# A change to a kernel

A Trainium2 kernel in Tile for eight cores. Each change is traced through the code before it is run; then its result is given, and at the end why.

## The inputs

From the reference program:

~~~python
kernel_name = 'mk_xattn_ffn_d1_seqx_r4_f50d2b'
~~~

The reference program's inputs, by name, type and shape, before any split over the cores:

~~~text
x: bfloat16 [8, 256, 512]
ctx_2048: bfloat16 [8, 256, 512]
mask_Bx1x2048_fk1: bfloat16 [8, 1, 512]
L0_xattn_Wq: bfloat16 [256, 256]
L0_xattn_bq: bfloat16 [256]
L0_xattn_Wk: bfloat16 [256, 256]
L0_xattn_bk: bfloat16 [256]
L0_xattn_Wv: bfloat16 [256, 256]
L0_xattn_bv: bfloat16 [256]
L0_ffn_gate_w: bfloat16 [8, 512]
L0_ffn_w1: bfloat16 [8, 704, 512]
L0_ffn_w2: bfloat16 [8, 512, 352]
~~~

## The kernel

This version passes the check below.

~~~python
from collections import deque
import numpy as np
import ml_dtypes
from concourse import bass, mybir
F32 = mybir.dt.float32
F32R = mybir.dt.float32r
BF = mybir.dt.bfloat16
I32 = mybir.dt.int32
AF = mybir.ActivationFunctionType
ALU = mybir.AluOpType
AX = mybir.AxisListType
NE = 8
CAP = 56
IOFF = (0, 128, 224)
def input_shard_spec():
    ax = ("core_a", "core_b", "hbm")
    return {"x": (ax, None, None), "ctx_2048": (ax, None, None), "mask_Bx1x2048_fk1": (ax, None, None)}
def kernel(tc, ins, outs):
    nc = tc.nc
    V, A, G, T = nc.vector, nc.scalar, nc.gpsimd, nc.tensor
    x, ctx, mask = ins["x"], ins["ctx_2048"], ins["mask_Bx1x2048_fk1"]
    Wq, Wk, Wv = ins["L0_xattn_Wq"], ins["L0_xattn_Wk"], ins["L0_xattn_Wv"]
    bq, bk, bv = ins["L0_xattn_bq"], ins["L0_xattn_bk"], ins["L0_xattn_bv"]
    gw, w1, w2 = ins["L0_ffn_gate_w"], ins["L0_ffn_w1"], ins["L0_ffn_w2"]
    out = outs[0]
    cst = np.zeros((128, 128 + 128 + CAP), np.float32)
    cst[:, 0:128] = np.eye(128)
    cst[:, 128:256] = np.triu(np.ones((128, 128)), 1)
    cst[:, 256:] = np.arange(1, CAP + 1)[None, :]
    cst_d = nc.inline_tensor(cst.astype(ml_dtypes.bfloat16), name="c_bf")
    cf = np.zeros((128, 140), np.float32)
    cf[:, 0:128] = np.eye(128)
    cf[:, 132:140] = np.arange(128)[:, None] // 16 == np.arange(8)[None, :]
    cf[:, 128:132] = (np.arange(128)[:, None] // 16) % 4 == np.arange(4)[None, :]
    cf_d = nc.inline_tensor(cf, name="c_f32")
    with (
        tc.sbuf_pool(name="const", bufs=1) as cp,
        tc.sbuf_pool(name="work", bufs=2) as wp,
        tc.sbuf_pool(name="ffn", bufs=3) as fp,
        tc.psum_pool(name="ps_av", bufs=1) as ps_av,
        tc.psum_pool(name="ps_m", bufs=1) as ps_m,
        tc.psum_pool(name="ps_gu", bufs=2) as ps_gu,
        tc.manual_schedule(engines={mybir.EngineType.PE, mybir.EngineType.Activation, mybir.EngineType.DVE, mybir.EngineType.Pool}),
    ):
        ep_open = tc.sbuf_pool(name="exp", bufs=14)
        ep = ep_open.__enter__()
        sc_open = tc.psum_pool(name="ps_sc", bufs=2)
        ps_sc = sc_open.__enter__()
        ps_l = None
        def ct(shape, dt, name):
            return cp.tile(shape, dt, name=name)
        cs = ct([128, 2, 512], BF, "cs")
        xs = ct([128, 2, 512], BF, "xs")
        nc.sync.dma_start(out=xs[:, 0, :], in_=x[0, 0:128, :])
        nc.scalar.dma_start(out=xs[:, 1, :], in_=x[0, 128:256, :])
        nc.scalar.dma_start(out=cs[:], in_=ctx[0].rearrange("(k p) t -> p k t", p=128))
        wT = {}
        for nm, w in (("k", Wk), ("q", Wq), ("v", Wv)):
            wT[nm] = ct([128, 2, 256], BF, "wT" + nm)
            nc.sync.dma_start_transpose(out=wT[nm][:], in_=w[:, :])
        junk = ct([128, 256], BF, "junk")
        V.memset(junk[:], 0.0)
        gws = ct([8, 512], BF, "gws")
        bb = ct([128, 2, 2], BF, "bb")
        mT = ct([128, 4], BF, "mT")
        cfs = ct([128, 140], F32, "cfs")
        with nc.allow_non_contiguous_dma("tiny"):
            nc.gpsimd.dma_start(out=bb[:, 1, :], in_=bk.rearrange("(k p) -> p k", p=128))
            nc.gpsimd.dma_start(out=bb[:, 0, :], in_=bq.rearrange("(k p) -> p k", p=128))
        nc.gpsimd.dma_start(out=cfs[:], in_=cf_d[:, :])
        with nc.allow_non_contiguous_dma("tiny"):
            nc.gpsimd.dma_start(out=mT[:], in_=mask[0].rearrange("o (k p) -> p (o k)", p=128))
        nc.scalar.dma_start(out=gws[:], in_=gw[:, :])
        ident32, hm, hm8 = cfs[:, 0:128], cfs[:, 128:132], cfs[:, 132:140]
        bvB = ct([128, 256], BF, "bvB")
        nc.gpsimd.dma_start(out=bvB[:], in_=bv.rearrange("(o c) -> o c", o=1).broadcast_to([128, 256]))
        cb = ct([128, 256 + CAP], BF, "cb")
        nc.gpsimd.dma_start(out=cb[:], in_=cst_d[:, :])
        ident, utri, iota1 = cb[:, 0:128], cb[:, 128:256], cb[:, 256 : 256 + CAP]
        ident32r = ct([128, 128], F32R, "ident32r")
        xT = ct([128, 4, 256], BF, "xT")
        nc.sync.dma_start_transpose(out=xT[:], in_=x[0])
        w1f = w1.rearrange("e o h -> (e o) h")
        w2f = w2.rearrange("e h i -> (e h) i")
        w1A = ct([128, 4, 4, 1408], BF, "w1A")
        w1P = [w1A[:, p] for p in range(4)]
        w2A = ct([128, 4, 3, 1024], BF, "w2A")
        w2P = [w2A[:, p] for p in range(4)]
        for p in range(4):
            nc.sync.dma_start_transpose(out=w1P[p], in_=w1f[1408 * p : 1408 * p + 1408, :])
            nc.sync.dma_start_transpose(out=w2P[p][:, 0:2, :], in_=w2f[1024 * p : 1024 * p + 1024, 0:256])
            nc.sync.dma_start_transpose(out=w2P[p][:, 2:3, :], in_=w2f[1024 * p : 1024 * p + 1024, 224:352])
        wps = ps_av.tile([128, 512], F32, name="wps", tag="av")
        for _ in range(18):
            T.matmul(wps[:, 0:256], lhsT=junk[:, 0:128], rhs=junk[:], start=True, stop=True)
        tw = ct([1, 1], F32, "tw")
        V.memset(tw[:], 1.0)
        tw2 = ct([1, 1], F32, "tw2")
        A.activation(out=tw2[:], in_=tw[:], func=AF.Exp)
        mhalf = ct([128, 2], F32, "mhalf")
        V.memset(mhalf[:], -0.5)
        vaug = ct([128, 4, 16, 32], BF, "vaug")
        V.memset(vaug[:, 0:2], 0.0)
        st = ct([128, 2, 6], F32, "st")
        mv = ct([128, 2, 2], F32, "mv")
        for k in range(2):
            V.bn_stats(out=st[:, k, :], in_=xs[:, k, :])
        for k in range(2):
            V.bn_aggr(out=mv[:, k, :], in_=st[:, k, :])
        rs = ct([128, 2], F32, "rs")
        V.tensor_scalar_add(out=rs[:], in0=mv[:, :, 1], scalar1=1e-5)
        G.tensor_tensor(out=rs[:], in0=rs[:], in1=mhalf[:], op=ALU.pow)
        G.memset(vaug[:, 2:4, :, 17:32], 0.0)
        xn = ct([128, 2, 512], BF, "xn")
        for k in range(2):
            V.tensor_scalar(out=xn[:, k, :], in0=xs[:, k, :], scalar1=mv[:, k, 0:1], scalar2=rs[:, k : k + 1],
                            op0=ALU.subtract, op1=ALU.mult)
        bcol = ct([128, 2, 2], F32, "bcol")
        V.tensor_copy(out=bcol[:], in_=bb[:])
        bm0 = ct([128, 1], F32, "bm0")
        V.tensor_tensor(out=bm0[:], in0=bcol[:, 0, 0:1], in1=hm[:, 0:1], op=ALU.mult)
        def pad_rows(p):
            G.memset(w2P[p][0:32, 2, :], 0.0)
        kT = [ct([128, 512], BF, f"kT{b}") for b in range(2)]
        qf = [None, ct([128, 512], BF, "qf")]
        qz = [[ct([128, 512], BF, f"qz{b}_{j}") for j in range(4)] for b in range(2)]
        qps = []
        def project(b, i):
            nm, src = (("q", xn), ("k", cs))[i]
            ps = ps_gu.tile([128, 512], F32, name="proj", tag="gu")
            for k in range(2):
                T.matmul(ps[:], lhsT=wT[nm][:, k, 128 * b : 128 * b + 128], rhs=src[:, k, :], start=(k == 0), stop=(k == 1))
            bc = bcol[:, i, b : b + 1]
            if i:
                if b == 0:
                    A.activation(out=kT[b][:], in_=ps[:], func=AF.Identity, bias=bc)
                else:
                    V.tensor_scalar_add(out=kT[b][:], in0=ps[:], scalar1=bc)
            elif b == 0:
                A.activation(out=qz[b][0][:, 0:256], in_=ps[:, 0:256], func=AF.Identity, bias=bm0[:], scale=hm[:, 0:1])
                V.tensor_scalar(out=qz[b][0][:, 256:], in0=ps[:, 256:], scalar1=bc, scalar2=hm[:, 0:1], op0=ALU.add, op1=ALU.mult)
                qps.append(ps)
            else:
                V.tensor_scalar_add(out=qf[b][:], in0=ps[:], scalar1=bc)
        def split_heads(b, j):
            if b:
                V.tensor_scalar(out=qz[b][j][:], in0=qf[b][:], scalar1=hm[:, j : j + 1], scalar2=None, op0=ALU.mult)
            else:
                V.tensor_scalar(out=qz[b][j][:], in0=qps[0][:], scalar1=bcol[:, 0, 0:1], scalar2=hm[:, j : j + 1], op0=ALU.add, op1=ALU.mult)
        project(0, 1)
        project(0, 0)
        wps2 = ps_m.tile([128, 512], F32, name="wps2", tag="m")
        for _ in range(10):
            T.matmul(wps2[:, 0:256], lhsT=junk[:, 0:128], rhs=junk[:], start=True, stop=True)
        split_heads(0, 1)
        mTf = ct([128, 4], F32, "mTf")
        V.tensor_copy(out=mTf[:], in_=mT[:])
        V.tensor_copy(out=ident32r[:], in_=ident32)
        bvm = ct([128, 4, 256], BF, "bvm")
        def make_v(s):
            ps = (ps_m, ps_gu)[s % 2].tile([128, 512], F32, name="vps", tag=("m", "gu")[s % 2])
            V.tensor_scalar(out=bvm[:, s, :], in0=bvB[:], scalar1=mTf[:, s : s + 1], scalar2=None, op0=ALU.mult)
            G.tensor_copy(out=vaug[:, s, :, 16:17], in_=mT[:, s : s + 1].unsqueeze(1).broadcast_to([128, 16, 1]))
            for k in range(2):
                T.matmul(ps[:, 0:256], lhsT=cs[:, k, 128 * s : 128 * s + 128], rhs=wT["v"][:, k, :], start=(k == 0), stop=(k == 1))
            V.scalar_tensor_tensor(out=vaug[:, s, :, 0:16], in0=ps[:, 0:256].rearrange("p (h d) -> p h d", d=16),
                                   scalar=mTf[:, s : s + 1],
                                   in1=bvm[:, s, :].rearrange("p (h d) -> p h d", d=16), op0=ALU.mult, op1=ALU.add)
        es = {}
        def score(k, pr):
            g, s = divmod(k, 4)
            b, j = g // 2, 2 * (g % 2) + pr
            sc = ps_sc.tile([128, 2, 512], F32, name="sc", tag="sc")
            for i in range(2):
                T.matmul(sc[:, i, :], lhsT=kT[b][64 * i : 64 * i + 64, 128 * s : 128 * s + 128],
                         rhs=qz[b][j][64 * i : 64 * i + 64, :], start=True, stop=True)
            e = ep.tile([128, 2, 512], BF, name="e", tag="e")
            A.activation(out=e[:], in_=sc[:], func=AF.Exp, scale=0.25)
            es[k, pr] = e
        xTr = ct([128, 4, 256], F32R, "xTr")
        at = [ct([128, 4, 128], F32R, f"at{p}") for p in range(2)]
        dens = ct([128, 4, 4, 4], F32, "dens")
        avs = {}
        def attend(k):
            g, s = divmod(k, 4)
            b, u = divmod(g, 2)
            if s == 0:
                avs[g] = ps_av.tile([128, 512], F32, name="av", tag="av")
            av = avs[g]
            for pr in range(2):
                for i in range(2):
                    o = 32 * (2 * i + pr)
                    T.matmul(av[o : o + 32, :], lhsT=vaug[:, s, 8 * b + 2 * u + pr + 4 * i, :], rhs=es[k, pr][:, i, :],
                             start=(s == 0), stop=(s == 3))
            if s == 3:
                ao = wp.tile([128, 512], F32R, name="ao")
                if calm[0]:
                    A.copy(out=ao[:], in_=av[:])
                else:
                    V.tensor_copy(out=ao[:], in_=av[:])
                avs[g] = ao
        def turn(g):
            b, u = divmod(g, 2)
            ao = avs[g]
            tp = ps_av.tile([128, 512], F32, name="tp", tag="av")
            for t in range(4):
                T.transpose(tp[:, 128 * t : 128 * t + 128].bitcast(F32R), ao[:, 128 * t : 128 * t + 128], ident32r[:])
            dn = dens[:, g]
            V.reciprocal(out=dn, in_=tp[:].rearrange("p (t j d) -> p t j d", t=4, j=4)[:, :, :, 16])
            rd = wp.tile([128, 4, 4], F32, name="rd")
            V.scalar_tensor_tensor(out=rd[:], in0=dn, scalar=1e30, in1=mTf[:].unsqueeze(2).broadcast_to([128, 4, 4]), op0=ALU.min, op1=ALU.mult)
            tv = tp[:].rearrange("p (m r d) -> p m r d", m=8, r=2)[:, :, :, 0:16]
            own = at[b][:].rearrange("p t (i c) -> p (t i) c", i=2)[:, :, 32 * u : 32 * u + 32]
            V.tensor_tensor(out=own.rearrange("p m (r d) -> p m r d", r=2), in0=tv,
                            in1=rd[:].rearrange("p t (i r) -> p (t i) r", i=2).unsqueeze(3).broadcast_to([128, 8, 2, 16]), op=ALU.mult)
        gT = ct([128, 4, 8], F32R, "gT")
        gc = ct([8, 512], F32, "gc")
        def make_gate():
            G.tensor_copy(out=xTr[:], in_=xT[:])
            gst = ct([8, 6], F32, "gst")
            gmv = ct([8, 2], F32, "gmv")
            V.bn_stats(out=gst[:], in_=gws[:])
            V.bn_aggr(out=gmv[:], in_=gst[:])
            V.tensor_scalar(out=gc[:], in0=gws[:], scalar1=gmv[:, 0:1], scalar2=None, op0=ALU.subtract)
        def turn_gate():
            gps = ps_m.tile([128, 512], F32, name="gps", tag="m")
            for k in range(4):
                T.transpose(gps[:, 8 * k : 8 * k + 8], gc[:, 128 * k : 128 * k + 128], ident32[0:8, 0:8])
            V.tensor_copy(out=gT[:], in_=gps[:, 0:32].rearrange("p (k e) -> p k e", k=4))
        lgx = ct([128, 2, 8], F32, "lgx")
        def gate_x(p):
            ps = ps_gu.tile([128, 512], F32, name="lgx", tag="gu")
            for k in range(4):
                T.matmul(ps[:, 0:8], lhsT=xTr[:, k, 128 * p : 128 * p + 128], rhs=gT[:, k, :], start=(k == 0), stop=(k == 3))
            V.tensor_copy(out=lgx[:, p, :], in_=ps[:, 0:8])
        ovf = ct([128, 2, 8], BF, "ovf")
        ones = ct([128, 128], BF, "ones")
        G.memset(ones[:], 1.0)
        bad = ct([1, 16], F32, "bad")
        bads = ct([1, 8, 16], F32, "bads")
        alarm = ct([1, 1], I32, "alarm")
        NC = 80
        group = [list(range(8))]
        told = []
        def check():
            good = ct([128, NC], BF, "good")
            hi = ct([128, 64], BF, "hi")
            dn = dens[:].rearrange("p a b c -> p (a b c)")
            G.tensor_scalar(out=hi[:], in0=dn, scalar1=1e18, scalar2=None, op0=ALU.is_le)
            G.tensor_scalar(out=good[:, 0:64], in0=dn, scalar1=1e-18, scalar2=None, op0=ALU.is_ge)
            G.tensor_tensor(out=good[:, 0:64], in0=good[:, 0:64], in1=hi[:], op=ALU.mult)
            G.tensor_scalar(out=good[:, 64:80], in0=ovf[:].rearrange("p a e -> p (a e)"), scalar1=float(CAP), scalar2=None, op0=ALU.is_le)
            told.append(good)
        def tell():
            good = told.pop()
            tot = ps_av.tile([128, 512], F32, name="tot", tag="av")
            T.matmul(tot[:, 0:NC], lhsT=ones[:], rhs=good[:], start=True, stop=True)
            cnt = ct([1, 1], F32, "cnt")
            V.reduce_sum(out=cnt[:], in_=tot[0:1, 0:NC], axis=AX.X)
            V.tensor_scalar(out=bad[:], in0=cnt[:].broadcast_to([1, 16]), scalar1=128.0 * NC - 0.5, scalar2=None, op0=ALU.is_lt)
            told.append(tc.collective(replica_groups=group, shared_outs=[bads[:]], sems=1))
            cc = told[0].__enter__()
            told.append(cc)
            told.append(cc.remote_dma_broadcast_einops(bads[:], bad[:], remote_sem=cc.sems[0], repeat="R p f -> S p R f"))
        def heard():
            block, cc, inc = told
            cc.wait_inc(cc.sems[0], inc, acquire=[bads[:]])
            block.__exit__(None, None, None)
            V.reduce_max(out=alarm[:], in_=bads[:].rearrange("p r f -> p (r f)"), axis=AX.X)
        def alarm_flag():
            return nc.values_load(alarm[0:1, 0:1], min_val=0, max_val=1)
        every = [[ct([128, 8, 256], BF, f"every{p}{h}") for h in range(2)] for p in range(2)]
        def ship(p, h, zz):
            e = every[p][h]
            with tc.collective(replica_groups=group, shared_outs=[e[:]], sems=1) as cc:
                inc = cc.remote_dma_broadcast_einops(e[:], zz, remote_sem=cc.sems[0], repeat="R p f -> S p R f")
                cc.wait_inc(cc.sems[0], inc, acquire=[e[:]])
            nc.sync.dma_start(out=out[:, 128 * p : 128 * p + 128, 256 * h : 256 * h + 256].rearrange("r p f -> p r f"), in_=e[:])
        def redo(flag):
            ep_open.__exit__(None, None, None)
            rp_open = tc.sbuf_pool(name="redo", bufs=1)
            rp = rp_open.__enter__()
            def rt(shape, dt, name):
                return rp.tile(shape, dt, name=name)
            with tc.If(flag > 0):
                mk = rt([128, 512], F32, "mk")
                off = rt([128, 512], F32, "off")
                mps = ps_l.tile([128, 512], F32, name="mps", tag="l")
                for c in range(4):
                    T.matmul(mps[:, 128 * c : 128 * c + 128], lhsT=mT[:, c : c + 1].broadcast_to([128, 128]), rhs=ident, start=True, stop=True)
                V.tensor_copy(out=mk[:], in_=mps[:])
                V.tensor_scalar(out=off[:], in0=mk[:], scalar1=-1.0, scalar2=1e6, op0=ALU.add, op1=ALU.mult)
                atf = rt([128, 2, 4, 128], F32R, "atf")
                qs = rt([128, 2, 512], BF, "qs")
                ks = rt([128, 2, 512], BF, "ks")
                for b in range(2):
                    V.tensor_copy(out=ks[:, b, :], in_=kT[b][:])
                    V.tensor_copy(out=qs[:, b, :], in_=qz[b][0][:])
                    for j in range(1, 4):
                        V.tensor_tensor(out=qs[:, b, :], in0=qs[:, b, :], in1=qz[b][j][:], op=ALU.add)
                with tc.For_i(0, 2) as b:
                    with tc.For_i(0, 8) as h:
                        qh = rp.tile([128, 512], BF, name="qh")
                        V.tensor_scalar(out=qh[:], in0=qs[:, bass.ds(b, 1), :].rearrange("p o t -> p (o t)"),
                                        scalar1=hm8[:, bass.ds(h, 1)], scalar2=None, op0=ALU.mult)
                        for t in range(4):
                            ss = ps_l.tile([128, 512], F32, name="ss", tag="l")
                            T.matmul(ss[:], lhsT=qh[:, 128 * t : 128 * t + 128], rhs=ks[:, bass.ds(b, 1), :].rearrange("p o t -> p (o t)"),
                                     start=True, stop=True)
                            d = rp.tile([128, 512], F32, name="d")
                            V.scalar_tensor_tensor(out=d[:], in0=ss[:], scalar=0.25, in1=mk[:], op0=ALU.mult, op1=ALU.mult)
                            V.tensor_tensor(out=d[:], in0=d[:], in1=off[:], op=ALU.add)
                            top = rp.tile([128, 1], F32, name="top")
                            V.reduce_max(out=top[:], in_=d[:], axis=AX.X)
                            V.tensor_scalar(out=top[:], in0=top[:], scalar1=-1.0, scalar2=None, op0=ALU.mult)
                            ex = rp.tile([128, 512], BF, name="ex")
                            A.activation(out=ex[:], in_=d[:], func=AF.Exp, bias=top[:])
                            ept = ps_l.tile([128, 512], F32, name="ept", tag="l")[:, :].bitcast(BF)
                            for c in range(4):
                                T.transpose(ept[:, 128 * c : 128 * c + 128], ex[:, 128 * c : 128 * c + 128], ident)
                            exT = rp.tile([128, 4, 128], BF, name="exT")
                            V.tensor_copy(out=exT[:], in_=ept[:, 0:512].rearrange("p (c t) -> p c t", c=4))
                            avf = ps_l.tile([128, 512], F32, name="avf", tag="l")
                            for c in range(4):
                                T.matmul(avf[:, 0:32], lhsT=exT[:, c, :], rhs=vaug[:, c, bass.ds(8 * b + h, 1), :].rearrange("p o d -> p (o d)"),
                                         start=(c == 0), stop=(c == 3))
                            rf = rp.tile([128, 1], F32, name="rf")
                            V.tensor_scalar_max(out=rf[:], in0=avf[:, 16:17], scalar1=1e-30)
                            V.reciprocal(out=rf[:], in_=rf[:])
                            V.tensor_scalar(out=atf[:, bass.ds(b, 1), t, bass.ds(16 * h, 16)].rearrange("p o d -> p (o d)"), in0=avf[:, 0:16],
                                            scalar1=rf[:], scalar2=mTf[:, t : t + 1], op0=ALU.mult, op1=ALU.mult)
                zf = rt([128, 2, 512], F32, "zf")
                cwf = rt([128, 2, 8], F32, "cwf")
                xbT = rt([128, 2, 4, 128], BF, "xbT")
                for p in range(2):
                    lf = ps_l.tile([128, 512], F32, name="lf", tag="l")
                    yf = ps_l.tile([128, 512], F32, name="yf", tag="l")
                    for k in range(4):
                        T.matmul(lf[:, 0:8], lhsT=xTr[:, k, 128 * p : 128 * p + 128], rhs=gT[:, k, :], start=(k == 0), stop=False)
                    for k in range(4):
                        T.matmul(lf[:, 0:8], lhsT=atf[:, p, k, :], rhs=gT[:, k, :], start=False, stop=(k == 3))
                    for k in range(4):
                        T.transpose(yf[:, 128 * k : 128 * k + 128].bitcast(F32R), atf[:, p, k, :], ident32r[:])
                    lgf = rp.tile([128, 8], F32, name="lgf")
                    V.tensor_copy(out=lgf[:], in_=lf[:, 0:8])
                    mf = rp.tile([128, 8], F32, name="mf")
                    V.max(out=mf[:], in_=lgf[:])
                    sf = rp.tile([128, 8], F32, name="sf")
                    V.tensor_scalar(out=sf[:], in0=lgf[:], scalar1=mf[:, 1:2], scalar2=None, op0=ALU.is_ge)
                    V.tensor_tensor(out=zf[:, p, :], in0=yf[:], in1=xs[:, p, :], op=ALU.add)
                    bsf = rp.tile([128, 6], F32, name="bsf")
                    bmf = rp.tile([128, 2], F32, name="bmf")
                    V.bn_stats(out=bsf[:], in_=zf[:, p, :])
                    V.bn_aggr(out=bmf[:], in_=bsf[:])
                    r = rp.tile([128, 1], F32, name="rsf")
                    V.tensor_scalar_add(out=r[:], in0=bmf[:, 1:2], scalar1=1e-5)
                    G.tensor_tensor(out=r[:], in0=r[:], in1=mhalf[:, 0:1], op=ALU.pow)
                    nf = rp.tile([128, 1], F32, name="nf")
                    V.tensor_scalar(out=nf[:], in0=mf[:, 0:1], scalar1=r[:], scalar2=-1.0, op0=ALU.mult, op1=ALU.mult)
                    cf_ = cwf[:, p, :]
                    A.activation(out=cf_, in_=lgf[:], func=AF.Exp, bias=nf[:], scale=r[:])
                    V.tensor_tensor(out=cf_, in0=cf_, in1=sf[:], op=ALU.mult)
                    uf = rp.tile([128, 1], F32, name="uf")
                    V.reduce_sum(out=uf[:], in_=cf_, axis=AX.X)
                    V.reciprocal(out=uf[:], in_=uf[:])
                    V.tensor_scalar(out=cf_, in0=cf_, scalar1=uf[:], scalar2=0.5, op0=ALU.mult, op1=ALU.mult)
                    xf = rp.tile([128, 512], BF, name="xf")
                    V.tensor_scalar(out=xf[:], in0=zf[:, p, :], scalar1=bmf[:, 0:1], scalar2=r[:], op0=ALU.subtract, op1=ALU.mult)
                    xp = ps_l.tile([128, 512], F32, name="xp", tag="l")[:, :].bitcast(BF)
                    for k in range(4):
                        T.transpose(xp[:, 128 * k : 128 * k + 128], xf[:, 128 * k : 128 * k + 128], ident)
                    V.tensor_copy(out=xbT[:, p], in_=xp[:, 0:512].rearrange("p (k t) -> p k t", k=4))
                with tc.For_i(0, 4) as q:
                    with tc.For_i(0, 2) as p:
                        with tc.For_i(0, 2) as ee:
                            gf = [ps_l.tile([128, 512], F32, name=f"gf{h}", tag="l") for h in range(2)]
                            for h in range(2):
                                for k in range(4):
                                    T.matmul(gf[h][:, 0:352], lhsT=xbT[:, bass.ds(p, 1), k, :].rearrange("p o t -> p (o t)"),
                                             rhs=w1A[:, bass.ds(q, 1), k, bass.ds(704 * ee + 352 * h, 352)].rearrange("p o t -> p (o t)"), start=(k == 0), stop=(k == 3))
                            tf = rp.tile([128, 352], F32, name="tf")
                            A.activation(out=tf[:], in_=gf[0][:, 0:352], func=AF.Tanh, scale=0.5)
                            V.scalar_tensor_tensor(out=tf[:], in0=tf[:], scalar=1.0, in1=gf[0][:, 0:352], op0=ALU.add, op1=ALU.mult)
                            af = rp.tile([128, 352], BF, name="af")
                            V.tensor_tensor(out=af[:], in0=tf[:], in1=gf[1][:, 0:352], op=ALU.mult)
                            ap = ps_l.tile([128, 512], F32, name="ap", tag="l")[:, :].bitcast(BF)
                            for i in range(3):
                                T.transpose(ap[:, 128 * i : 128 * i + 128], af[:, IOFF[i] : IOFF[i] + 128], ident)
                            aT = rp.tile([128, 3, 128], BF, name="aT")
                            V.tensor_copy(out=aT[:], in_=ap[:, 0:384].rearrange("p (i t) -> p i t", i=3))
                            yq = ps_l.tile([128, 512], F32, name="yq", tag="l")
                            for i in range(3):
                                T.matmul(yq[:], lhsT=aT[:, i, :], rhs=w2A[:, bass.ds(q, 1), i, bass.ds(512 * ee, 512)].rearrange("p o t -> p (o t)"), start=(i == 0), stop=(i == 2))
                            zs = zf[:, bass.ds(p, 1), :].rearrange("p o t -> p (o t)")
                            V.scalar_tensor_tensor(out=zs, in0=yq[:], scalar=cwf[:, bass.ds(p, 1), bass.ds(ee + 2 * q, 1)].rearrange("p o t -> p (o t)"),
                                                   in1=zs, op0=ALU.mult, op1=ALU.add)
                zb = rt([128, 2, 512], BF, "zb")
                V.tensor_copy(out=zb[:], in_=zf[:])
                for p in range(2):
                    for h in range(2):
                        ship(p, h, zb[:, p, 256 * h : 256 * h + 256])
            rp_open.__exit__(None, None, None)
        later = []
        flag = []
        calm = [False]
        def settle():
            todo = later[:]
            later.clear()
            for f in todo:
                f()
        def ffn(p):
            late = p == 1
            cyc = [0]
            def bank(name):
                if not late:
                    return ps_m.tile([128, 512], F32, name=name, tag="m")[:, :]
                if name not in ("yp", "op", "tps"):
                    return ps_l.tile([128, 512], F32, name=name, tag="l")[:, :]
                cyc[0] += 1
                if cyc[0] % 2:
                    return ps_av.tile([128, 512], F32, name=name, tag="av")[:, :]
                return ps_m.tile([128, 512], F32, name=name, tag="m")[:, :]
            def gu_bank():
                if late:
                    return ps_l.tile([128, 2, 256], F32, name="gu2", tag="l")[:, :, :]
                cyc[0] += 1
                if calm[0] and cyc[0] % 2 == 0:
                    return ps_l.tile([128, 2, 256], F32, name="gu2", tag="l")[:, :, :]
                return ps_gu.tile([128, 2, 256], F32, name="gu", tag="gu")[:, :, :]
            small = bank if late else (lambda name: ps_gu.tile([128, 512], F32, name=name, tag="gu")[:, :])
            yps = bank("yps")
            T.matmul(yps, lhsT=ident, rhs=xs[:, p, :], start=True, stop=False)
            yield 0.26, 1.0 if late else 0.9
            lg = wp.tile([128, 8], F32, name="lg")
            mx = wp.tile([128, 8], F32, name="mx")
            sel = wp.tile([128, 8], BF, name="sel")
            bst = wp.tile([128, 6], F32, name="bst")
            bmv = wp.tile([128, 2], F32, name="bmv")
            r = wp.tile([128, 1], F32, name="r")
            def logits():
                lps = small("lps")
                for k in range(4):
                    T.matmul(lps[:, 0:8], lhsT=at[p][:, k, :], rhs=gT[:, k, :], start=(k == 0), stop=(k == 3))
                return lps
            def pick(lps):
                V.tensor_tensor(out=lg[:], in0=lps[:, 0:8], in1=lgx[:, p, :], op=ALU.add)
                V.max(out=mx[:], in_=lg[:])
                V.tensor_scalar(out=sel[:], in0=lg[:], scalar1=mx[:, 1:2], scalar2=None, op0=ALU.is_ge)
            def rows():
                for k in range(4):
                    T.matmul(yps[:, 128 * k : 128 * k + 128], lhsT=at[p][:, k, :], rhs=ident32r[:], start=False, stop=(k == 3))
            def norm():
                V.bn_stats(out=bst[:], in_=yps)
                V.bn_aggr(out=bmv[:], in_=bst[:])
                V.tensor_scalar_add(out=r[:], in0=bmv[:, 1:2], scalar1=1e-5)
                G.tensor_tensor(out=r[:], in0=r[:], in1=mhalf[:, 0:1], op=ALU.pow)
            if late:
                rows()
                lps = logits()
                norm()
                pick(lps)
            else:
                lps = logits()
                rows()
                pick(lps)
                norm()
            y1 = wp.tile([128, 512], F32, name="y1")
            xb = wp.tile([128, 512], BF, name="xb")
            if late:
                A.copy(out=y1[:], in_=yps)
            yield 0.7, 0.9
            cps = small("cum")
            T.matmul(cps[:, 0:8], lhsT=utri, rhs=sel[:], start=True, stop=True)
            posm = ovf[:, p, :]
            V.scalar_tensor_tensor(out=posm, in0=cps[:, 0:8], scalar=1.0, in1=sel[:], op0=ALU.add, op1=ALU.mult)
            P = wp.tile([128, 8, CAP], BF, name="P")
            def place(a, b):
                V.tensor_tensor(out=P[:, a:b, :], in0=iota1.unsqueeze(1).broadcast_to([128, b - a, CAP]),
                                in1=posm[:, a:b].unsqueeze(2).broadcast_to([128, b - a, CAP]), op=ALU.is_equal)
            place(0, 4 if late else 2)
            V.tensor_scalar(out=xb[:], in0=y1[:] if late else yps, scalar1=bmv[:, 0:1], scalar2=r[:], op0=ALU.subtract, op1=ALU.mult)
            if not late:
                place(2, 4)
            nm = wp.tile([128, 1], F32, name="nm")
            def rest():
                place(4, 8)
                V.tensor_scalar(out=nm[:], in0=mx[:, 0:1], scalar1=r[:], scalar2=-1.0, op0=ALU.mult, op1=ALU.mult)
                if not late:
                    V.tensor_copy(out=y1[:], in_=yps)
            yield 0.1, 1.7 if not late else 1.2
            xds = {}
            def dispatch(q):
                dps = bank("dps") if late or q > 1 else small("dps")
                for k in range(4):
                    T.matmul(dps[:, 2 * CAP * k : 2 * CAP * (k + 1)], lhsT=xb[:, 128 * k : 128 * k + 128],
                             rhs=P[:, 2 * q : 2 * q + 2, :].rearrange("p e c -> p (e c)"), start=True, stop=True)
                xd = fp.tile([128, 4, 2 * CAP], BF, name=f"xd{p}", bufs=4)
                src = dps[:, 0 : 8 * CAP].rearrange("p (k c) -> p k c", k=4)
                if calm[0]:
                    A.activation(out=xd[:], in_=src, func=AF.Copy)
                else:
                    V.tensor_copy(out=xd[:], in_=src)
                xds[q] = xd
            acs = {}
            def up(e):
                w, xd, c0 = w1P[e // 2], xds[e // 2], CAP * (e % 2)
                apart = late and e == 7
                gu = gu_bank()
                gs = [gu[:, 0, :], gu_bank()[:, 1, :] if apart else gu[:, 1, :]]
                th = fp.tile([128, 3 * CAP], F32, name=f"th{p}")
                a1 = fp.tile([128, 3 * CAP], F32, name=f"a1{p}")
                def gate():
                    A.activation(out=th[:], in_=gs[0][:, 0 : 3 * CAP], func=AF.Tanh, scale=0.5)
                    V.scalar_tensor_tensor(out=a1[:], in0=th[:], scalar=1.0, in1=gs[0][:, 0 : 3 * CAP], op0=ALU.add, op1=ALU.mult)
                def evac():
                    if not apart:
                        gate()
                    ac = fp.tile([128, 3 * CAP], BF, name=f"ac{p}", bufs=8 if late else 5)
                    V.tensor_tensor(out=ac[:], in0=a1[:], in1=gs[1][:, 0 : 3 * CAP], op=ALU.mult)
                    acs[e] = ac
                for half in range(2):
                    for i in range(3):
                        o = 704 * (e % 2) + 352 * half + IOFF[i]
                        for k in range(4):
                            T.matmul(gs[half][:, CAP * i : CAP * i + CAP], lhsT=w[:, k, o : o + 128], rhs=xd[:, k, c0 : c0 + CAP],
                                     start=(k == 0), stop=(k == 3))
                        if i == 2 and half:
                            later.append(evac)
                        elif i == 2 and apart:
                            later.append(gate)
                        yield 0.13, 0.0
            ysb = wp.tile([128, 4, 512], BF, name="ysb")
            def down(q, h0=0, h1=2, name="yp"):
                a, b = 256 * h0, 256 * h1
                yp = bank(name)
                for i in range(3):
                    for ee in range(2):
                        m = 64 if i < 2 else CAP
                        T.matmul(yp[64 * ee : 64 * ee + m, a:b], lhsT=acs[2 * q + ee][:, CAP * i : CAP * i + m],
                                 rhs=w2P[q][:, i, 512 * ee + a : 512 * ee + b], start=(i == 0), stop=(i == 2))
                if calm[0]:
                    A.activation(out=ysb[:, q, a:b], in_=yp[:, a:b], func=AF.Copy)
                else:
                    V.tensor_copy(out=ysb[:, q, a:b], in_=yp[:, a:b])
            def weights():
                pe = wp.tile([128, 8], F32, name="pe")
                A.activation(out=pe[:], in_=lg[:], func=AF.Exp, bias=nm[:], scale=r[:])
                V.tensor_tensor(out=pe[:], in0=pe[:], in1=sel[:], op=ALU.mult)
                sm = wp.tile([128, 1], F32, name="sm")
                V.reduce_sum(out=sm[:], in_=pe[:], axis=AX.X)
                V.reciprocal(out=sm[:], in_=sm[:])
                cw = wp.tile([128, 8], BF, name="cw")
                V.tensor_scalar(out=cw[:], in0=pe[:], scalar1=sm[:], scalar2=0.5, op0=ALU.mult, op1=ALU.mult)
                G.memset(Pw[:, :, CAP:64], 0.0)
                G.tensor_tensor(out=Pw[:, :, 0:CAP], in0=P[:], in1=cw[:].unsqueeze(2).broadcast_to([128, 8, CAP]), op=ALU.mult)
            Pw = wp.tile([128, 8, 64], BF, name="Pw")
            Pc = wp.tile([128, 4, 128], BF, name="Pc")
            dispatch(0)
            yield 0.27, 0.0
            dispatch(1)
            rest()
            yield 0.27, 0.7
            for q in range(4):
                if not late:
                    pad_rows(q)
                yield from up(2 * q)
                if q >= 2:
                    settle()
                    down(q - 2, 0, 1 if late else 2)
                    yield 0.45 if late else 0.9, 0.0
                yield from up(2 * q + 1)
                if q + 2 < 4:
                    dispatch(q + 2)
                    yield 0.27, 0.0
                if q == 0:
                    later.append(weights)
                if q == 2:
                    tpb = (bank if late else small)("tps").bitcast(BF)
                    for qq in range(4):
                        T.transpose(tpb[:, 128 * qq : 128 * qq + 128], Pw[:, 2 * qq : 2 * qq + 2, :].rearrange("p e c -> p (e c)"), ident)
                    (A.copy if calm[0] else V.tensor_copy)(out=Pc[:], in_=tpb[:, 0:512].rearrange("p (q c) -> p q c", q=4))
                    yield 0.3, 0.0
            settle()
            down(2, 0, 1 if late else 2)
            yield 0.45 if late else 0.9, 0.4
            z = wp.tile([128, 512], BF, name="z")
            ev = every[p]
            def combine(op, a, b, qs):
                for q in qs:
                    T.matmul(op[:, 0 : b - a], lhsT=Pc[:, q, :], rhs=ysb[:, q, a:b], start=(q == 0), stop=(q == 3))
            def finish(op, a, b):
                V.tensor_tensor(out=z[:, a:b], in0=op[:, 0 : b - a], in1=y1[:, a:b], op=ALU.add)
            def send(cc, h):
                return cc.remote_dma_broadcast_einops(ev[h][:], z[:, 256 * h : 256 * h + 256], remote_sem=cc.sems[h], repeat="R p f -> S p R f")
            def store(cc, h, inc):
                cc.wait_inc(cc.sems[h], inc, acquire=[ev[h][:]])
                nc.sync.dma_start(out=out[:, 128 * p : 128 * p + 128, 256 * h : 256 * h + 256].rearrange("r p f -> p r f"), in_=ev[h][:])
            settle()
            if not late:
                down(3)
                yield 0.9, 0.8
                op = bank("op")
                combine(op, 0, 512, range(4))
                finish(op, 0, 512)
                heard()
                with tc.collective(replica_groups=group, shared_outs=[e[:] for e in ev], sems=2) as cc:
                    incs = [send(cc, h) for h in range(2)]
                    for h in range(2):
                        store(cc, h, incs[h])
            else:
                with tc.collective(replica_groups=group, shared_outs=[e[:] for e in ev], sems=2) as cc:
                    down(0, 1, 2, "low")
                    down(3, 0, 1)
                    op = [bank("low op")]
                    combine(op[0], 0, 256, range(4))
                    finish(op[0], 0, 256)
                    incs = [send(cc, 0)]
                    down(1, 1, 2, "low")
                    down(2, 1, 2)
                    down(3, 1, 2)
                    op.append(bank("low op"))
                    combine(op[1], 256, 512, range(4))
                    finish(op[1], 256, 512)
                    incs.append(send(cc, 1))
                    flag.append(alarm_flag())
                    for h in range(2):
                        store(cc, h, incs[h])
        urgent = deque()
        fillers = deque()
        for s in range(4):
            fillers.append((s, 0.45, lambda s=s: make_v(s)))
        fillers.append((5, 0.5, lambda: project(1, 1)))
        fillers.append((6, 0.5, lambda: project(1, 0)))
        fillers.append((8, 0.0, make_gate))
        fillers.append((11, 0.3, turn_gate))
        fillers.append((13, 0.5, lambda: gate_x(0)))
        fillers.append((14, 0.5, lambda: gate_x(1)))
        splits = {5: (0, 2), 6: (0, 3), 9: (1, 0), 10: (1, 1), 11: (1, 2), 12: (1, 3)}
        for k in range(0, 16, 2):
            n = 2 * k + 5
            if k < 14:
                urgent.append((n, 0.7, lambda k=k: (attend(k), attend(k + 1))))
            else:
                urgent.append((31, 0.4, lambda: attend(14)))
                urgent.append((33, 0.4, lambda: attend(15)))
            if k % 4 == 2:
                urgent.append((n + (1 if k == 6 else 2), 0.3, lambda k=k: turn(k // 4)))
        genA = ffn(0)
        alive = True
        ready, chain = 19, 3
        def step(gen):
            nonlocal alive
            try:
                return next(gen)
            except StopIteration:
                alive = False
                return 0.0, 0.0
        for n in range(32):
            settle()
            score(n // 2, n % 2)
            if n in splits:
                split_heads(*splits[n])
            budget = 0.45 if n < 24 else 0.62
            if chain and alive and n >= ready:
                c, l = step(genA)
                budget -= c
                ready = n + max(1, int(l / 0.9 + 0.99))
                chain -= 1
            while urgent and urgent[0][0] <= n:
                _, c, f = urgent.popleft()
                f()
                budget -= c
            while fillers and fillers[0][0] <= n and budget > 0.1:
                _, c, f = fillers.popleft()
                f()
                budget -= c
            while alive and budget > 0.06 and n >= ready:
                c, l = step(genA)
                budget -= c
                if l:
                    ready = n + max(1, int(l / 0.9 + 0.99))
        calm[0] = True
        sc_open.__exit__(None, None, None)
        l_open = tc.psum_pool(name="ps_l", bufs=4)
        ps_l = l_open.__enter__()
        clock, ready_a = 0.0, 0.0
        gen_b, ready_b, chain_b = ffn(1), 0.0, True
        waits = 0
        checked = None
        while alive or gen_b is not None or urgent:
            if not urgent and not (chain_b and gen_b is not None and ready_b <= clock):
                settle()
            if checked is not None and clock > checked + 1.5:
                tell()
                checked = None
            if urgent and waits <= 0:
                _, c, f = urgent.popleft()
                f()
                settle()
                clock += c
                waits, ready_b = (1.0, clock) if not urgent else (0.9, 0.0)
                waits_end = clock + waits
                continue
            if urgent and clock >= waits_end:
                waits = 0
                continue
            b_ok = not urgent and gen_b is not None and ready_b <= clock
            a_ok = alive and ready_a <= clock
            if b_ok and (chain_b or not a_ok):
                try:
                    c, l = next(gen_b)
                    clock += c
                    ready_b = clock + l
                    if l == 0.7:
                        chain_b = False
                        check()
                        checked = clock
                except StopIteration:
                    gen_b = None
            elif a_ok:
                c, l = step(genA)
                clock += c
                ready_a = clock + l
            else:
                clock += 0.1
        redo(flag[0])
        l_open.__exit__(None, None, None)
~~~

## The check

Each version is built for the chip and then run in the instruction-level simulator with its race detector on. The run must end, and the outputs must be finite and agree with the reference within bounds. A version can fail by a data race, a semaphore race, a deadlock, NaN or inf, wrong values, a read of memory that it has not written, or a refusal by the build. The simulator fills memory that was never written with NaN and refuses most reads of bytes that still belong to an earlier tile. Tile gives a tile its slot at its first write; tiles of one tag take their slots in the order in which the code first writes them, while other ready work may be reordered; a deadlock over slots is found when the kernel is built.

## Change 1, to the kernel above

~~~diff
--- before.py
+++ after.py
@@ -111,45 +111,48 @@
         V.tensor_scalar_add(out=rs[:], in0=mv[:, :, 1], scalar1=1e-5)
         G.tensor_tensor(out=rs[:], in0=rs[:], in1=mhalf[:], op=ALU.pow)
         G.memset(vaug[:, 2:4, :, 17:32], 0.0)
+        bcol = ct([128, 2, 2], F32, "bcol")
+        V.tensor_copy(out=bcol[:], in_=bb[:])
+        bm0 = ct([128, 1], F32, "bm0")
+        V.tensor_tensor(out=bm0[:], in0=bcol[:, 0, 0:1], in1=hm[:, 0:1], op=ALU.mult)
         xn = ct([128, 2, 512], BF, "xn")
         for k in range(2):
             V.tensor_scalar(out=xn[:, k, :], in0=xs[:, k, :], scalar1=mv[:, k, 0:1], scalar2=rs[:, k : k + 1],
                             op0=ALU.subtract, op1=ALU.mult)
-        bcol = ct([128, 2, 2], F32, "bcol")
-        V.tensor_copy(out=bcol[:], in_=bb[:])
-        bm0 = ct([128, 1], F32, "bm0")
-        V.tensor_tensor(out=bm0[:], in0=bcol[:, 0, 0:1], in1=hm[:, 0:1], op=ALU.mult)
         def pad_rows(p):
             G.memset(w2P[p][0:32, 2, :], 0.0)
         kT = [ct([128, 512], BF, f"kT{b}") for b in range(2)]
-        qf = [None, ct([128, 512], BF, "qf")]
+        qf = [ct([128, 512], BF, f"qf{b}") for b in range(2)]
         qz = [[ct([128, 512], BF, f"qz{b}_{j}") for j in range(4)] for b in range(2)]
         qps = []
         def project(b, i):
             nm, src = (("q", xn), ("k", cs))[i]
+            bc = bcol[:, i, b : b + 1]
+            if b == 0 and i == 0:
+                for h, pool in enumerate((ps_gu, ps_m)):
+                    ps = pool.tile([128, 512], F32, name="proj", tag=("gu", "m")[h])
+                    for k in range(2):
+                        T.matmul(ps[:, 0:256], lhsT=wT[nm][:, k, 0:128], rhs=src[:, k, 256 * h : 256 * h + 256], start=(k == 0), stop=(k == 1))
+                    qps.append(ps)
+                A.activation(out=qz[b][0][:, 0:256], in_=qps[0][:, 0:256], func=AF.Identity, bias=bm0[:], scale=hm[:, 0:1])
+                V.tensor_scalar(out=qz[b][0][:, 256:], in0=qps[1][:, 0:256], scalar1=bc, scalar2=hm[:, 0:1], op0=ALU.add, op1=ALU.mult)
+                for h in range(2):
+                    V.tensor_scalar_add(out=qf[b][:, 256 * h : 256 * h + 256], in0=qps[h][:, 0:256], scalar1=bc)
+                return
             ps = ps_gu.tile([128, 512], F32, name="proj", tag="gu")
             for k in range(2):
                 T.matmul(ps[:], lhsT=wT[nm][:, k, 128 * b : 128 * b + 128], rhs=src[:, k, :], start=(k == 0), stop=(k == 1))
-            bc = bcol[:, i, b : b + 1]
-            if i:
-                if b == 0:
-                    A.activation(out=kT[b][:], in_=ps[:], func=AF.Identity, bias=bc)
-                else:
-                    V.tensor_scalar_add(out=kT[b][:], in0=ps[:], scalar1=bc)
+            if i == 0:
+                V.tensor_scalar_add(out=qf[b][:], in0=ps[:], scalar1=bc)
             elif b == 0:
-                A.activation(out=qz[b][0][:, 0:256], in_=ps[:, 0:256], func=AF.Identity, bias=bm0[:], scale=hm[:, 0:1])
-                V.tensor_scalar(out=qz[b][0][:, 256:], in0=ps[:, 256:], scalar1=bc, scalar2=hm[:, 0:1], op0=ALU.add, op1=ALU.mult)
-                qps.append(ps)
+                A.activation(out=kT[b][:], in_=ps[:], func=AF.Identity, bias=bc)
             else:
-                V.tensor_scalar_add(out=qf[b][:], in0=ps[:], scalar1=bc)
+                V.tensor_scalar_add(out=kT[b][:], in0=ps[:], scalar1=bc)
         def split_heads(b, j):
-            if b:
-                V.tensor_scalar(out=qz[b][j][:], in0=qf[b][:], scalar1=hm[:, j : j + 1], scalar2=None, op0=ALU.mult)
-            else:
-                V.tensor_scalar(out=qz[b][j][:], in0=qps[0][:], scalar1=bcol[:, 0, 0:1], scalar2=hm[:, j : j + 1], op0=ALU.add, op1=ALU.mult)
+            V.tensor_scalar(out=qz[b][j][:], in0=qf[b][:], scalar1=hm[:, j : j + 1], scalar2=None, op0=ALU.mult)
         project(0, 1)
         project(0, 0)
-        wps2 = ps_m.tile([128, 512], F32, name="wps2", tag="m")
+        wps2 = ps_av.tile([128, 512], F32, name="wps2", tag="av")
         for _ in range(10):
             T.matmul(wps2[:, 0:256], lhsT=junk[:, 0:128], rhs=junk[:], start=True, stop=True)
         split_heads(0, 1)
~~~

### Trace

1. The diff, hunk by hunk.
 - `bcol` and `bm0`, with their two V instructions, move ahead of the `xn` loop. They read `bb` and `cfs`.
 - `qf` becomes two tiles, `qf0` and `qf1`, each `[128, 512]` BF in pool `const`.
 - `project(0, 0)` gets its own branch: two PSUM tiles, one of tag `gu` and one of tag `m`, each filled in columns 0:256. Both go into `qps`. One A and one V instruction write `qz[0][0]`, and two V instructions write `qf[0]`.
 - The other `project` cases are reordered as `if i == 0` / `elif b == 0` / `else`.
 - `split_heads` always reads `qf[b]`.
 - `wps2` moves from `ps_m` tag `m` to `ps_av` tag `av`.

2. The moved constants. `bcol` reads `bb`, which two gpsimd DMAs write (`bb[:, 1, :]` and `bb[:, 0, :]`). `bm0` reads `hm`, which is `cfs[:, 128:132]`, written by the `cfs` DMA. All three are issued above the new place, so the names and bytes exist. Could V now block something those DMAs need? Pool issues them before `G.tensor_tensor(out=rs[:]...)`, the first Pool instruction here that waits on V. V waits on the DMAs, and the DMAs wait on nothing from V. `xn` then waits for `rs`, which Pool computes from the V instruction before `bcol`. The graph is acyclic, and the move costs only delay.

3. Branches of `project`, call by call.
 - `project(0, 1)`: i=1, b=0. The new branch is skipped and `elif b == 0` has A write `kT[0]`, as before.
 - `project(0, 0)`: the new branch, then `return`.
 - `project(1, 1)`: i=1, b=1, the `else`, where V writes `kT[1]`.
 - `project(1, 0)`: `if i == 0` writes `qf[1]`.
 `bc = bcol[:, i, b : b + 1]` is now set before every use. No case is swapped.

4. Indices in the new branch. For h=0 the pool is `ps_gu`, and `rhs=src[:, k, 0:256]` with k=0,1 sums both halves of the contraction over `wT["q"][:, k, 0:128]`. For h=1 the pool is `ps_m` and rhs is `256:512`, into columns 0:256 of the other tile. `qz[0][0][:, 0:256]` comes from `qps[0][:, 0:256]` and `qz[0][0][:, 256:]` from `qps[1][:, 0:256]`, both 256 wide. `qf[0]` gets 0:256 from h=0 and 256:512 from h=1, so all 512 columns are written. Columns 256:512 of either PSUM tile are unwritten; does anything read them? Every reader of `qps` slices `0:256`, and the old full-width `in0=qps[0][:]` in `split_heads` is removed.

5. Accumulation flags. The two groups lie in two banks, one in `gu` and one in `m`. The Trainium skill's PSUM page says a `first_mm` clears the bits of its own 2 KiB bank on the quadrants written. The h=1 start therefore cannot disturb h=0, and h=0 has already stopped. Each group starts at k=0.

6. Values. Old `split_heads(0, j)` produced bf16 of (ps+bias)·hm. The new one rounds ps+bias to bf16, then multiplies by hm. `hm` holds 0 or 1, so a selected row keeps the same bf16 value and the others are zero. `qz[0][0]` keeps its formulas: scale `hm` with bias `bm0` equal to bias·hm on A, and add then mult on V. `redo` sums the four `qz[0][j]` and sees the same numbers.

7. When `qf[0]` and `qz[0][j]` are read. `split_heads(0, 1)` follows `project(0, 0)` on V. Then n=5 runs `(0, 2)` and n=6 runs `(0, 3)`. `score` uses j=0,1 for k=0..3 (n=0..7), and j=2,3 start at k=4, n=8. `qf[0]` is in a bufs=1 constant tile that nothing else writes. V after V through SBUF needs a wait; Tile tracks the read after write and makes it.

8. Slots of `m` (one buffer). The old first tile was `wps2`; now the first is `proj` h=1, and the second is `vps` of `make_v(0)`. The latter's PE write must wait for V's reads of `qps[1]`: the `qz` tensor_scalar and the h=1 add. Both precede, on V, the `bvm` write of `make_v(0)`, and neither needs any later PE work. `qps` keeps a Python reference to the tile; does a later read use it after release? `qps` occurs nowhere outside `project` now.

9. Slots of `gu` (two). First is k `proj`, second q `proj` h=0, third `vps` of `make_v(1)`. The third waits for A's `kT[0]`, which needs only the first matmuls and `bcol`. The count of `gu` tiles is unchanged.

10. Slots of `av` (one). `wps`, then `wps2`, then `av` of `attend(0)`. `wps` has only PE writes, finished earlier in PE order, so `wps2` gets the slot. `wps2` also has no reader, and `attend(0)` comes later on PE. Neither tile is read, so the junk sums reach nothing; the first `attend` matmuls have `start=(s == 0)` on each 32-partition strip and clear their own quadrant. PE has no cycle here.

11. Bank conflicts. A reads `qps[0]` and V also reads it in the h=0 add. The PSUM page warns that ScalarE and VectorE reads of one bank × quadrant collide. Here both accesses are to one tile, and Tile serializes same-bank pairs of two engines within a tensor. V's first read is of `qps[1]`, a different bank from A's. PE's `wps2` writes sit in the `av` bank, apart from both.

12. Operand rules. `V.tensor_scalar` takes one PSUM tensor plus SBUF scalars and writes BF to SBUF. `A.activation` takes `[128, 1]` fp32 scale and bias. All operands start at partition 0, so the two-quadrant hang of the vector page does not arise.

13. Space: 1024 new bytes per partition for `qf0`. PSUM is unchanged: 1 + 1 + 2 + 4 = 8 banks.
 - `const` before the change: large items w1A 45056, w2A 24576, `every` 16384, `qz` 8192, `vaug`, `xTr` and `at` 4096 each, the rest smaller: 130452 in all.
 - `work`: 13420 × 2 = 26840.
 - `ffn`: xd 7168, th 4032, a1 4032, ac 1680 + 2688 = 19600.
 - `exp`: 14 × 2048 = 28672; `redo`, which replaces it, has 29568 in its large tiles and about 400 in small ones, near 29970.
 The larger state is 130452 + 26840 + 19600 + 29970 = 206862, then 207886 with `qf0`. Rounding small tiles up to 32 bytes adds near 1000, so about 208900. The SBUF page gives about 208 KiB = 212992. Roughly 4 KiB remain, so the new tile fits.

14. Weighing. No finding survives. The riskiest new access is the h=1 projection in the single `m` slot, shared with `make_v(0)`; it is closed by `qps[1][:, 0:256]` being read for the last time inside `project`, ahead of `make_v` on V. Next is the narrower SBUF margin, which the sum leaves positive. The forecast is that the version passes.

Verdict before the run: it passes the check (chance of passing: 94 in 100).

### Result

The version passed the check.

## Why change 1 passed

A near version deadlocked:

~~~text
concourse.bass_interp.DeadlockException: Deadlock detected!
Tile vps_269 (needed by I-272, InstMatmult from kernel.py::171) is waiting for a slot of tag 'm' of pool 'ps_m' (bufs=1); all of that tag's slots are held by proj_225.
If the tiles on a line above must be live at the same time, raise bufs= for their tag or give some of them another tag.
Core 0, ins I-273, InstMatmult from kernel.py::171 deadlocked waiting for instruction I-272, InstMatmult from kernel.py::171 to start in instruction I-273
Core 0, ins I-274, InstTensorScalarPtr from kernel.py::172 deadlocked waiting for instruction I-273, InstMatmult from kernel.py::171 to complete in instruction I-274
[cut]
~~~

From that version to this one:

~~~diff
--- before.py
+++ after.py
@@ -123,5 +123,5 @@
             G.memset(w2P[p][0:32, 2, :], 0.0)
         kT = [ct([128, 512], BF, f"kT{b}") for b in range(2)]
-        qf = [None, ct([128, 512], BF, "qf")]
+        qf = [ct([128, 512], BF, f"qf{b}") for b in range(2)]
         qz = [[ct([128, 512], BF, f"qz{b}_{j}") for j in range(4)] for b in range(2)]
         qps = []
@@ -137,4 +137,6 @@
                 A.activation(out=qz[b][0][:, 0:256], in_=qps[0][:, 0:256], func=AF.Identity, bias=bm0[:], scale=hm[:, 0:1])
                 V.tensor_scalar(out=qz[b][0][:, 256:], in0=qps[1][:, 0:256], scalar1=bc, scalar2=hm[:, 0:1], op0=ALU.add, op1=ALU.mult)
+                for h in range(2):
+                    V.tensor_scalar_add(out=qf[b][:, 256 * h : 256 * h + 256], in0=qps[h][:, 0:256], scalar1=bc)
                 return
             ps = ps_gu.tile([128, 512], F32, name="proj", tag="gu")
@@ -148,10 +150,5 @@
                 V.tensor_scalar_add(out=kT[b][:], in0=ps[:], scalar1=bc)
         def split_heads(b, j):
-            if b:
-                V.tensor_scalar(out=qz[b][j][:], in0=qf[b][:], scalar1=hm[:, j : j + 1], scalar2=None, op0=ALU.mult)
-            else:
-                for h in range(2):
-                    V.tensor_scalar(out=qz[b][j][:, 256 * h : 256 * h + 256], in0=qps[h][:, 0:256], scalar1=bcol[:, 0, 0:1],
-                                    scalar2=hm[:, j : j + 1], op0=ALU.add, op1=ALU.mult)
+            V.tensor_scalar(out=qz[b][j][:], in0=qf[b][:], scalar1=hm[:, j : j + 1], scalar2=None, op0=ALU.mult)
         project(0, 1)
         project(0, 0)
~~~

The easiest place to break is the only slot of tag `m`. `project(0, 0)` now puts its second half there, and `make_v(0)`, a filler at n=0, needs the slot next.

In the passing version the last read of that half is `V.tensor_scalar_add(out=qf[b][:, 256 * h : 256 * h + 256], in0=qps[h][:, 0:256], scalar1=bc)` with h=1, before `return`. It precedes every V instruction of `make_v(0)` and needs only `bcol` and matmuls already issued. `split_heads` then reads `qf[b]` in SBUF.

The near version had `split_heads` read `qps[h]`, also at n=5 and n=6 through `splits`. Its message shows `vps_269` waiting for tag `m`, all held by `proj_225`, with I-272, I-273 and the V instruction I-274 stuck behind it. The missing link is cut; likely it is `split_heads(0, 2)`, which V reaches only after `make_v(0)`'s `scalar_tensor_tensor`, which waits for `vps`. V's order is fixed because the code lists DVE in `tc.manual_schedule`.

The deciding rule comes from the message and the code: with bufs=1, a tile's last read must not follow, in the fixed engine order, work that waits for the next tile of that tag.

The trace in hindsight. The forecast was right. Step 8 decided it, for the cause the near version's message shows.

Two statements are off, without effect. Step 8 says "`qps` occurs nowhere outside `project` now": the list is still made outside by `qps = []`; what is true is that no read stands outside. Step 13 says "about 400 in small ones, near 29970": the ten small `redo` tiles hold 148 bytes, 320 when padded to 32 each, so the pool is 29716 unpadded. The unpadded total with `qf0` is 207632, not 207886, and still fits.

The pass settles the slot orders, the space and the values in the simulator. Step 11's bank safety on the chip was not run.

To carry over. When a projection's half moves into a one-slot PSUM tag under a fixed engine order, find its last read, including reads made later through a saved list. Check that this read comes before any instruction on that engine that depends on the tag's next tile.
